# A change to a kernel

A Trainium2 kernel in Tile. Each change is traced through the code before it is run; then its result is given, and at the end why.

## The inputs

From the reference program:

~~~python
kernel_name = 'mk_adj_preln_d1_adj_256_c98efe'
def setup_inputs(seed: int = 0):
    np.random.seed(seed)
    _w = jnp.asarray
    def _rec_inputs():
        import jax
        import jax.numpy as jnp
        _gk = jax.random.key(seed)
        x = 7.22e-05 + 1 * jax.random.normal(jax.random.fold_in(_gk, 1), (32, 512, 256), jnp.float32)
        _w = (1.0 + jnp.arange(512, dtype=jnp.float32)) ** -0.5
        _w = _w / _w.mean()
        _pij = jnp.clip(0.0625 * _w[:, None] * _w[None, :], 0.0, 1.0)
        _a = jax.random.uniform(jax.random.fold_in(_gk, 2), (32, 512, 512)) < _pij
        _a = jnp.logical_or(_a, jnp.swapaxes(_a, -1, -2))
        _a = jnp.logical_or(_a, jnp.eye(512, dtype=bool))
        _af = _a.astype(jnp.float32)
        adj = _af
        return x, adj
    x, adj = _rec_inputs()
    def _L0_gnn_setup():
        import jax, jax.numpy as jnp
        import numpy as np
        from jax import lax
        DIM = 256
        EPS = 1e-05
        def _bn(h, g, b, m, v):
            scale = g / jnp.sqrt(v + EPS)
            return h * scale[None, :, None] + (b - m * scale)[None, :, None]
        def _conv1d(h, w, pad):
            return lax.conv_general_dilated(h, w, window_strides=(1,), padding=[(pad, pad)], dimension_numbers=('NCH', 'OIH', 'NCH'))
        key = jax.random.key(seed)
        ks = jax.random.split(key, 16)
        bs, n, d = (16, 2048, DIM)
        s = 0.05
        return {'x': jax.random.normal(ks[0], (bs, n, d), jnp.float32), 'mask': jnp.ones((bs, n, n), jnp.float32), 'w_se': jax.random.normal(ks[1], (3, d), jnp.float32) * s, 'b_se': jnp.zeros((3,), jnp.float32), 'conv1_w': jax.random.normal(ks[2], (d, d, 1), jnp.float32) * s, 'bn1_g': jnp.ones((d,), jnp.float32), 'bn1_b': jnp.zeros((d,), jnp.float32), 'bn1_m': jnp.zeros((d,), jnp.float32), 'bn1_v': jnp.ones((d,), jnp.float32), 'conv2_w': jax.random.normal(ks[3], (d, d, 17), jnp.float32) * s, 'bn2_g': jnp.ones((d,), jnp.float32), 'bn2_b': jnp.zeros((d,), jnp.float32), 'bn2_m': jnp.zeros((d,), jnp.float32), 'bn2_v': jnp.ones((d,), jnp.float32), 'w_msg': jax.random.normal(ks[4], (d, d), jnp.float32) * s, 'b_msg': jnp.zeros((d,), jnp.float32), 'w_ih': jax.random.normal(ks[5], (3 * d, 2 * d), jnp.float32) * s, 'b_ih': jnp.zeros((3 * d,), jnp.float32), 'w_hh': jax.random.normal(ks[6], (3 * d, d), jnp.float32) * s, 'b_hh': jnp.zeros((3 * d,), jnp.float32)}
    _L0_gnn_all = _L0_gnn_setup()
    _L0_gnn_in = {k: v for k, v in _L0_gnn_all.items() if k in ('w_se', 'b_se', 'conv1_w', 'bn1_g', 'bn1_b', 'bn1_m', 'bn1_v', 'conv2_w', 'bn2_g', 'bn2_b', 'bn2_m', 'bn2_v', 'w_msg', 'b_msg', 'w_ih', 'b_ih', 'w_hh', 'b_hh', )}
    del _L0_gnn_all
    return {
        "x": x,
        "adj": adj,
        "L0_gnn_w_se": _L0_gnn_in["w_se"],
        "L0_gnn_b_se": _L0_gnn_in["b_se"],
        "L0_gnn_conv1_w": _L0_gnn_in["conv1_w"],
        "L0_gnn_bn1_g": _L0_gnn_in["bn1_g"],
        "L0_gnn_bn1_b": _L0_gnn_in["bn1_b"],
        "L0_gnn_bn1_m": _L0_gnn_in["bn1_m"],
        "L0_gnn_bn1_v": _L0_gnn_in["bn1_v"],
        "L0_gnn_conv2_w": _L0_gnn_in["conv2_w"],
        "L0_gnn_bn2_g": _L0_gnn_in["bn2_g"],
        "L0_gnn_bn2_b": _L0_gnn_in["bn2_b"],
        "L0_gnn_bn2_m": _L0_gnn_in["bn2_m"],
        "L0_gnn_bn2_v": _L0_gnn_in["bn2_v"],
        "L0_gnn_w_msg": _L0_gnn_in["w_msg"],
        "L0_gnn_b_msg": _L0_gnn_in["b_msg"],
        "L0_gnn_w_ih": _L0_gnn_in["w_ih"],
        "L0_gnn_b_ih": _L0_gnn_in["b_ih"],
        "L0_gnn_w_hh": _L0_gnn_in["w_hh"],
        "L0_gnn_b_hh": _L0_gnn_in["b_hh"],
    }
~~~

## The kernel

This version passes the check below.

~~~python
from contextlib import ExitStack
import concourse.bass as bass
import concourse.tile as tile
from concourse import mybir
from concourse.masks import make_identity
from concourse._compat import with_exitstack
F32 = mybir.dt.float32
AF = mybir.ActivationFunctionType
ALU = mybir.AluOpType
PSUM = bass.MemoryType.PSUM
P = 128
EPS = 1e-5
TAPS = 17
PAD = 8
_VECS = [
    ("bn1_g", 2), ("bn1_b", 2), ("bn1_m", 2), ("bn1_v", 2),
    ("bn2_g", 2), ("bn2_b", 2), ("bn2_m", 2), ("bn2_v", 2),
    ("b_ih", 6), ("b_hh", 6),
]
_COL = {}
_NCOL = 0
for _n, _w in _VECS:
    _COL[_n] = _NCOL
    _NCOL += _w
from itertools import islice
G = 4
U = 29
V = U + 1
Q = 18
TURNED = 8
LEAD = 9
ORDER = (3, 0, 4, 2, 1)
GSCALE = (0.5, -0.5, -1.0 / 6.0, 1.0 / 6.0, 1.0)
@with_exitstack
def kernel_body(
    ctx: ExitStack,
    tc: tile.TileContext,
    x: bass.AP,
    adj: bass.AP,
    vecs: bass.AP,
    b_se: bass.AP,
    b_msg: bass.AP,
    w_se: bass.AP,
    w_msg: bass.AP,
    conv1_w: bass.AP,
    conv2_w: bass.AP,
    w_ih: bass.AP,
    w_hh: bass.AP,
    out: bass.AP,
):
    nc = tc.nc
    B, N, D = x.shape
    NT = N // P
    ND = D // P
    NG = B // G
    NR = ND * G
    NU = G * U
    NH = ND * NU
    NZ = 2 * NH
    RV = NR * V
    const = ctx.enter_context(tc.tile_pool(name="const", bufs=1))
    front = ctx.enter_context(tc.tile_pool(name="front", bufs=2))
    cv = ctx.enter_context(tc.tile_pool(name="cv", bufs=1))
    dram = ctx.enter_context(tc.tile_pool(name="dram", bufs=1, space=bass.MemoryType.DRAM))
    cps = ctx.enter_context(tc.tile_pool(name="cps", bufs=2, space=PSUM))
    bps = ctx.enter_context(tc.tile_pool(name="bps", bufs=1, space=PSUM))
    acc = ctx.enter_context(tc.tile_pool(name="acc", bufs=2, space=PSUM))
    gps = ctx.enter_context(tc.tile_pool(name="gps", bufs=3, space=PSUM))
    ctx.enter_context(tc.manual_schedule())
    late = None
    now = 10.0
    def elements(t):
        n = 1
        for k in t.shape[1:]:
            n *= k
        return n
    class Engine:
        def __init__(self, engine, fixed, each):
            self.engine, self.fixed, self.each, self.free = engine, fixed, each, 0.0
        def behind(self, other):
            self.free = max(self.free, other.free + 0.1)
        def __getattr__(self, name):
            def issue(*tiles, **more):
                size = max(elements(t) for t in tiles if hasattr(t, "shape"))
                self.free = max(self.free, now) + self.fixed + self.each * size
                getattr(self.engine, name)(*tiles, **more)
            return issue
    dve, act = Engine(nc.vector, 0.12, 0.00108), Engine(nc.scalar, 0.16, 0.0009)
    def matmul(ps, lhsT, rhs, **more):
        nonlocal now
        now += max(0.22, elements(ps) / 600.0)
        nc.tensor.matmul(ps, lhsT, rhs, **more)
    def turn(ps, a):
        nonlocal now
        now += 0.11
        nc.tensor.transpose(ps, a, ident)
    def matmul_sum(ps, pairs):
        for i, (lhsT, rhs) in enumerate(pairs):
            matmul(ps, lhsT, rhs, start=(i == 0), stop=(i == len(pairs) - 1))
    def bank():
        return gps.tile([P, N], F32, name="ps_g")
    LATER = []
    def later(t, f):
        LATER.append((t, f))
    def settle():
        while LATER:
            LATER.pop(0)[1]()
    XS, HT, HB, HR, HG, XN, XR = {}, {}, {}, {}, {}, {}, {}
    NORMS, NORM_AT = {}, {}
    HD = {b: dram.tile([P, ND, N], F32, name=f"hd{b}") for b in range(B)}
    ND_ = {(b, d): dram.tile([P, N], F32, name=f"nd{b}_{d}") for b in range(B) for d in range(ND)}
    begun = 0
    def fetch(b, xs=None):
        XS[b] = front.tile([P, NT, D], F32, name="x_sb", bufs=2) if xs is None else xs
        nc.sync.dma_start(XS[b], x[b].rearrange("(c p) d -> p c d", p=P))
    def load(b, xs=None):
        if b not in XS:
            fetch(b, xs)
        NORMS[b] = norm(b)
        NORM_AT[b] = now + 7.0 if b >= G else 0.0
    def load_row(b):
        HR[b] = front.tile([P, ND, N], F32, name="hT", bufs=2)
        nc.sync.dma_start(HR[b], HD[b])
    def load_graph(b):
        if b < B and b not in HG and begun > b:
            HG[b] = front.tile([P, ND, N], F32, name="hTg", bufs=1)
            nc.sync.dma_start(HG[b], HD[b])
    def load_gates(b):
        if b >= B or b in HB:
            return
        HB[b] = late.tile([P, ND, N], F32, name="hTb", bufs=2)
        nc.sync.dma_start(HB[b], HD[b])
    def load_sums(b, d):
        if b < B and (b, d) not in XN:
            XN[b, d] = late.tile([P, N], F32, name="xnb", bufs=2)
            nc.sync.dma_start(XN[b, d], ND_[b, d])
    fetch(0)
    vec = const.tile([P, _NCOL], F32)
    nc.sync.dma_start(vec, vecs)
    w1 = const.tile([P, ND, D], F32)
    nc.sync.dma_start(w1, conv1_w)
    prep_ctx = ExitStack()
    prep = prep_ctx.enter_context(tc.tile_pool(name="prep", bufs=1))
    wraw = prep.tile([P, ND, 2, 3, 3, D], F32)
    nc.gpsimd.memset(wraw[:, :, 0, 0, 0, :], 0.0)
    wflat = wraw.rearrange("p i a b c o -> p i (a b c) o")
    wmsg = const.tile([P, ND, D + 3], F32)
    nc.sync.dma_start(wmsg[:, :, :D], w_msg)
    nc.sync.dma_start(wmsg[:, :, D:], w_se)
    bmsg = const.tile([P, D + 3], F32)
    nc.sync.dma_start(bmsg[:, :D], b_msg.to_broadcast([P, D]))
    nc.sync.dma_start(bmsg[:, D:], b_se.rearrange("k o -> o k").to_broadcast([P, 3]))
    ident = const.tile([P, P], F32)
    make_identity(nc, ident)
    mhalf = const.tile([P, 4], F32)
    nc.gpsimd.memset(mhalf, -0.5)
    def rsqrt(dst, var):
        n = dst.shape[-1]
        t = front.tile([P, 4], F32, name="veps")
        dve.tensor_scalar(t[:, :n], var, EPS, None, op0=ALU.add)
        nc.gpsimd.tensor_tensor(dst, t[:, :n], mhalf[:, :n], op=ALU.pow)
    def bn_affine(name):
        g, bb, m, v = (vec[:, _COL[f"{name}_{k}"] : _COL[f"{name}_{k}"] + ND] for k in "gbmv")
        sc = const.tile([P, ND], F32, name=f"{name}_scale")
        sh = const.tile([P, ND], F32, name=f"{name}_shift")
        rs = front.tile([P, ND], F32, name="bn_rs")
        rsqrt(rs, v)
        dve.tensor_tensor(sc, g, rs, op=ALU.mult)
        t = front.tile([P, ND], F32, name="bn_t")
        dve.tensor_tensor(t, m, sc, op=ALU.mult)
        dve.tensor_tensor(sh, bb, t, op=ALU.subtract)
        return sc, sh
    h1 = const.tile([P, Q, NR, V], F32)
    for q, v in ((slice(0, LEAD), slice(0, 1)), (slice(Q - 1, Q), slice(V - 2, V - 1)), (slice(0, Q), slice(V - 1, V))):
        nc.gpsimd.memset(h1[:, q, :, v], 0.0)
    class Graphs:
        def __init__(self):
            self.masks, self.asked = {}, 0
            self.aug = front.tile([P, NT, 5], F32, name="aug", bufs=1)
            self.augr = front.tile([P, NT, 4, 32], F32, name="augr", bufs=1)
            self.augl = front.tile([P, NT, 32], F32, name="augl", bufs=1)
            nc.gpsimd.memset(self.aug, 1.0)
            nc.gpsimd.memset(self.augr, 0.0)
            nc.gpsimd.memset(self.augl, -1.0)
            self.left = front.tile([P, P], F32, name="left", bufs=1)
            self.right = front.tile([P, N], F32, name="right", bufs=1)
        def ask(self, more):
            for k in range(self.asked, min(self.asked + more, NT * B)):
                b, c = k // NT, k % NT
                m = self.masks[b, c] = front.tile([P, N], F32, name="m_sb", bufs=3)
                rows = adj[b].rearrange("(k i) m -> i k m", i=32)
                if b < TURNED:
                    nc.sync.dma_start(m, adj[b, c * P : (c + 1) * P, :])
                for g in range(P // 32 if b >= TURNED else 0):
                    at = c * P + 32 * g
                    nc.sync.dma_start(
                        m[32 * g : 32 * g + 32, :].rearrange("i (k j) -> i k j", j=32),
                        rows[:, :, at : at + 32],
                    )
                self.asked = k + 1
    gr = Graphs()
    def norm(b):
        xs = XS[b]
        st = front.tile([P, NT, 6], F32, name="st")
        mv = front.tile([P, NT, 2], F32, name="mv")
        for c in range(NT):
            dve.bn_stats(st[:, c, :], xs[:, c, :])
            dve.bn_aggr(mv[:, c, :], st[:, c, :])
            if c % 2:
                yield 0.0
        rstd = front.tile([P, NT], F32, name="rstd")
        rsqrt(rstd, mv[:, :, 1])
        yield dve.free + 1.5
        shift = front.tile([P, NT], F32, name="shift")
        dve.scalar_tensor_tensor(
            shift, mv[:, :, 0], -1.0, rstd, op0=ALU.mult, op1=ALU.mult
        )
        yield dve.free + 0.2
        for c in range(NT):
            act.activation(
                xs[:, c, :], xs[:, c, :], AF.Identity, bias=shift[:, c : c + 1],
                scale=rstd[:, c : c + 1],
            )
            if c % 2:
                yield act.free + 0.2
    def norm_some(b):
        if now < NORM_AT[b]:
            return False
        NORM_AT[b] = next(NORMS[b], NORM_AT[b])
        if NORMS[b].gi_frame is None:
            del NORMS[b]
        return True
    def norm_t(b, d):
        xn = XS[b]
        if d == 0:
            HT[b] = front.tile([P, ND, N], F32, name="hT", bufs=2)
        ps = bank()
        for c in range(NT):
            turn(ps[:, c * P : (c + 1) * P], xn[:, c, d * P : (d + 1) * P])
        act.activation(HT[b][:, d, :], ps, AF.Relu)
        if d == ND - 1:
            XS.pop(b)
            nc.scalar.dma_start(HD[b], HT[b])
    def conv1(b, o):
        hT = HT[b] if b < G else HR[b]
        ps = bank()
        matmul_sum(ps, [(w1[:, i, o * P : (o + 1) * P], hT[:, i, :]) for i in range(ND)])
        r, h = o * G + b % G, V - 2
        blocks = ps[:, : Q * h].rearrange("p (v q) -> p q v", q=Q)
        for dst, src in (
            (h1[:, LEAD:, r, :h], blocks[:, :LEAD, :]),
            (h1[:, :LEAD, r, 1 : h + 1], blocks[:, LEAD:, :]),
            (h1[:, LEAD : LEAD + N - Q * h, r, h], ps[:, Q * h :]),
        ):
            act.activation(
                dst, src, AF.Relu, bias=bn1_sh[:, o : o + 1], scale=bn1_sc[:, o : o + 1],
            )
    def fives(src, n, new):
        flat = src.rearrange("p q e -> p (q e)")
        def get(k, some=n):
            return src[:, k : k + 3 * some - 2 : 3, :]
        def sub(dst, a, b):
            some = n if a < 3 else n - 1
            dve.tensor_tensor(dst[:, :some, :], get(a, some), get(b, some), op=ALU.subtract)
            if a > 2:
                at = [src[:, 3 * n - 3 + b, :], flat[:, (b - 3) * RV + 1 : (b - 2) * RV + 1]]
                dve.tensor_tensor(
                    dst[:, some, :], flat[:, (a - 3) * RV + 1 : (a - 2) * RV + 1], at[b > 2],
                    op=ALU.subtract,
                )
        def less2(dst, a, b):
            dve.scalar_tensor_tensor(dst, a, -2.0, b, op0=ALU.mult, op1=ALU.add)
        d1 = new()
        sub(d1, 3, 1)
        yield d1
        for a, b in ((2, 0), (4, 2)):
            t = new()
            sub(t, a, b)
            yield None
            if b == 0:
                less2(t, t, d1)
            else:
                less2(t, d1, t)
            yield t
        f2 = new()
        sub(f2, 3, 2)
        yield None
        t = new()
        sub(t, 2, 1)
        yield None
        less2(t, t, f2)
        yield t
        less2(f2, get(1), f2)
        yield f2
    def operands():
        for x1 in fives(
            h1.rearrange("p q r v -> p q (r v)"), 6,
            lambda: cv.tile([P, 6, RV], F32, name="x1", bufs=3),
        ):
            yield None
            if x1 is not None:
                yield from fives(x1, 2, lambda: cv.tile([P, 2, RV], F32, name="x2", bufs=6))
    def ends(x2):
        xd = cv.tile([P, 2, RV], F32, name="xd", bufs=2)
        d0 = x2[:, 0, :]
        d02 = bass.AP(d0.tensor, d0.offset, [d0.ap[0], (1, 2), (1, RV)])
        dve.tensor_tensor(
            xd, d02, x2[:, 1:2, :].to_broadcast([P, 2, RV]), op=ALU.subtract
        )
        return xd
    WD = [dram.tile([P, 3, ND, D], F32, name=f"wd{n}") for n in range(25)]
    def taps_of(get, new, inplace):
        t = new()
        dve.scalar_tensor_tensor(t, get(1), 2.0, get(0), op0=ALU.mult, op1=ALU.add)
        dve.scalar_tensor_tensor(t, get(2), 4.0, t, op0=ALU.mult, op1=ALU.add)
        yield t
        yield get(0)
        yield get(2)
        t = new()
        dve.tensor_tensor(t, get(0), get(1), op=ALU.subtract)
        dve.tensor_tensor(t, t, get(2), op=ALU.add)
        yield t
        s = t if inplace else new()
        dve.scalar_tensor_tensor(s, get(1), 2.0, t, op0=ALU.mult, op1=ALU.add)
        yield s
    WS, W_AT = [], []
    def new_w():
        return cv.tile([P, 3, ND, D], F32, name="w", bufs=3)
    def weights_first():
        outer = [
            taps_of(
                lambda k, i=i: wraw[:, i, :, :, k, :],
                lambda i=i: prep.tile([P, 2, 3, D], F32, name=f"g{i}", bufs=1),
                True,
            )
            for i in range(ND)
        ]
        for j1 in ORDER:
            g = []
            for o in outer:
                g.append(next(o))
                yield 0.0
            inner = [
                taps_of(
                    lambda k, i=i: g[i][:, :, k, :],
                    lambda i=i: prep.tile([P, 2, D], F32, name=f"gg{i}", bufs=2),
                    False,
                )
                for i in range(ND)
            ]
            for j2 in ORDER:
                gg = []
                for i in range(ND):
                    gg.append(next(inner[i]))
                    yield 0.0
                yield dve.free + 0.1
                w = new_w()
                for i in range(ND):
                    act.activation(
                        w[:, :2, i, :], gg[i], AF.Copy, scale=GSCALE[j1] * GSCALE[j2]
                    )
                nc.scalar.dma_start(WD[len(WS)][:, :2], w[:, :2])
                WS.append(w)
                W_AT.append(act.free + 0.2)
                yield 0.0
    def weights_again(m):
        w = new_w()
        k = 2 if m < 50 else 3
        nc.sync.dma_start(w[:, :k], WD[m % 25][:, :k])
        WS.append(w)
        W_AT.append(now + 6.0)
    def third_weight(m):
        w = WS[m]
        dve.tensor_tensor(w[:, 2], w[:, 0], w[:, 1], op=ALU.add)
        nc.gpsimd.dma_start(WD[m % 25][:, 2], w[:, 2])
    SUMS = []
    def sum_all():
        while SUMS:
            SUMS.pop(0)()
        settle()
    def summed(g):
        y = None
        def add(dst, a, b, op=ALU.add):
            SUMS.append(lambda: dve.tensor_tensor(dst, a, b, op=op))
        def copy(dst, src, scale):
            SUMS.append(lambda: later(
                dve.free + 0.1, lambda: act.activation(dst, src, AF.Copy, scale=scale)
            ))
        def more(dst, a, k, b, op=ALU.add):
            SUMS.append(
                lambda: dve.scalar_tensor_tensor(dst, a, k, b, op0=ALU.mult, op1=op)
            )
        def both(dst, got):
            ps, mid = got
            if mid is None:
                act.activation(dst, ps, AF.Copy)
                return
            dve.tensor_tensor(
                dst.rearrange("p (h n) -> p h n", h=2), ps.rearrange("p (h n) -> p h n", h=2),
                mid[:, None, :].to_broadcast([P, 2, NH]), op=ALU.add,
            )
        for j1 in ORDER:
            got = yield
            n3 = cv.tile([P, NZ], F32, name="n", bufs=3)
            both(n3, got)
            got = yield
            sum_all()
            z = cv.tile([P, 3, NZ], F32, name="z")
            zends = z[:, 0:3:2, :]
            both(z[:, 0, :], got)
            add(z[:, 0, :], z[:, 0, :], n3)
            got = yield
            both(z[:, 2, :], got)
            more(z[:, 2, :], n3, 4.0, z[:, 2, :])
            got = yield
            n2 = cv.tile([P, NZ], F32, name="n", bufs=3)
            both(n2, got)
            got = yield
            n1 = cv.tile([P, NZ], F32, name="n1")
            both(n1, got)
            add(n2, n1, n2, ALU.subtract)
            more(n1, n1, 2.0, n2, ALU.subtract)
            add(zends, zends, n1[:, None, :].to_broadcast([P, 2, NZ]))
            more(z[:, 1, :], n3, 2.0, n2)
            if j1 == 3:
                y = cv.tile([P, 3, 3, NZ], F32, name="y")
                copy(y[:, :, 0], z, 1.0)
                copy(y[:, :, 1], z, 2.0)
                copy(y[:, :, 2], z, 4.0)
            elif j1 in (0, 4):
                add(y[:, :, j1 // 2], y[:, :, j1 // 2], z)
            else:
                for f in range(3):
                    add(y[:, :, f], y[:, :, f], z, ALU.subtract if (f, j1) == (1, 2) else ALU.add)
        SUMS.append(lambda: EVAC.extend(
            (y, b, o) for b in range(g * G, (g + 1) * G) for o in range(ND)
        ))
        yield
    EVAC = []
    def evacuate():
        y, b, o = EVAC[0]
        if b >= G and b - G not in gated or act.free > now + 0.3:
            return False
        EVAC.pop(0)
        act.behind(dve)
        if o == 0:
            XC[b] = late.tile([P, ND, Q * U], F32, name="xconv", bufs=4)
        c = o * NU + b % G * U
        act.activation(
            XC[b][:, o, :].rearrange("p (u h k) -> p k h u", h=2, k=9),
            y.rearrange("p e f (h n) -> p (e f) h n", h=2)[:, :, :, c : c + U],
            AF.Identity, bias=bn2_sh[:, o : o + 1], scale=bn2_sc[:, o : o + 1],
        )
        if o == ND - 1:
            evacuated[b] = act.free + 0.2
        return True
    AHEAD = 3
    XC, evacuated, gated = {}, {}, set()
    X2, X_AT, XD = [], [], {}
    at_product = 0
    freed, made, made_at = -1, 0, 0.0
    def all_operands():
        for _ in range(NG):
            yield from operands()
    xs = all_operands()
    def operand_some():
        nonlocal freed
        if len(X2) >= min(at_product + 1 + AHEAD, 25 * NG) or len(X2) >= 25 * made:
            return False
        if len(X2) == 25 * (made - 1) and now < made_at:
            return False
        got = next(xs)
        if got is not None:
            X2.append(got)
            X_AT.append(dve.free + 0.2)
            if len(X2) % 25 == 21:
                freed = len(X2) // 25
        return True
    prepare, prepare_at = weights_first(), 16.0
    def prepare_some():
        nonlocal prepare_at
        if len(WS) >= 25 or len(WS) >= at_product + 3 or now < prepare_at:
            return False
        prepare_at = next(prepare)
        return True
    def convolution():
        nonlocal at_product
        def sides(t, first=0):
            return t.rearrange("p (r v) -> p r v", v=V)[:, :, first : first + U]
        def product(ps, *terms):
            for o in range(ND):
                matmul_sum(
                    ps[:, o * NU : (o + 1) * NU].rearrange("p (b u) -> p b u", u=U),
                    [
                        (w[:, k, i, o * P : (o + 1) * P], rows[:, i * G : (i + 1) * G, :])
                        for k, rows in terms
                        for i in range(ND)
                    ],
                )
        for g in range(NG):
            sums = summed(g)
            next(sums)
            done = None
            for n in range(25):
                at_product = m = 25 * g + n
                if n == 5:
                    yield lambda: not EVAC
                while 25 <= len(WS) < min(m + 3, 25 * NG):
                    weights_again(len(WS))
                if m == 24:
                    late_pools()
                yield lambda: len(X2) > m and len(WS) > m
                if 25 <= m + 1 < 50:
                    third_weight(m + 1)
                for k in (m, m + 1):
                    if 25 <= k < len(X2) and k not in XD:
                        XD[k] = ends(X2[k])
                        X_AT[k] = dve.free + 0.2
                yield max(X_AT[m], W_AT[m])
                w, x2 = WS[m], X2[m]
                ps = cps.tile([P, N], F32, name="ps_c")[:, :NZ]
                if g == 0:
                    d0, d1, d2 = sides(x2[:, 0, :]), sides(x2[:, 1, :]), sides(x2[:, 0, :], 1)
                    product(ps[:, :NH], (0, d0), (1, d1))
                    if done is not None:
                        sums.send(done)
                    yield now
                    product(ps[:, NH:], (0, d1), (1, d2))
                    mid = None
                else:
                    psb = bps.tile([P, N], F32, name="ps_b")[:, :NH]
                    product(psb, (2, sides(x2[:, 1, :])))
                    mid = cv.tile([P, NH], F32, name="mid", bufs=2)
                    act.activation(mid, psb, AF.Copy)
                    if done is not None:
                        sums.send(done)
                    yield now
                    for k in range(2):
                        product(ps[:, k * NH : (k + 1) * NH], (k, sides(XD[m][:, k, :])))
                    del XD[m]
                WS[m] = X2[m] = None
                done = ps, mid
                at_product = m + 1
                yield now
            sums.send(done)
    def late_pools():
        nonlocal late, wih, whh
        prep_ctx.close()
        late = ctx.enter_context(tc.tile_pool(name="late", bufs=1))
        whh = late.tile([P, ND, 3 * D], F32, name="whh")
        wih = late.tile([P, 2 * ND, 3 * D], F32, name="wih")
        nc.sync.dma_start(whh, w_hh)
        nc.sync.dma_start(wih, w_ih)
    wih = whh = None
    def messages(b, msg, c):
        ps = bank()[:, : D + 3]
        matmul_sum(ps, [(HG[b][:, i, c * P : (c + 1) * P], wmsg[:, i, :]) for i in range(ND)])
        dve.tensor_tensor(msg[:, c, :], ps[:, :D], bmsg[:, :D], op=ALU.add)
        dve.tensor_tensor(gr.aug[:, c, :3], ps[:, D:], bmsg[:, D:], op=ALU.add)
        if c % 2:
            m = msg[:, c - 1 : c + 1, :]
            later(dve.free + 0.1, lambda: act.activation(m, m, AF.Relu))
    def factors():
        aug, augl = gr.aug, gr.augl
        sq = front.tile([P, NT, 3], F32, name="sq")
        dve.tensor_tensor(sq, aug[:, :, :3], aug[:, :, :3], op=ALU.mult)
        dve.tensor_reduce(aug[:, :, 4:5], sq, axis=mybir.AxisListType.X, op=ALU.add)
        dve.tensor_scalar(augl[:, :, :3], aug[:, :, :3], 2.0, None, op0=ALU.mult)
        dve.tensor_scalar(augl[:, :, 3:4], aug[:, :, 4:5], -1.0, None, op0=ALU.mult)
        dve.tensor_copy(
            gr.augr[:, :, :, :5], aug[:, :, None, :].to_broadcast([P, NT, 4, 5])
        )
    def factors_t():
        ps = bank()
        turn(ps[:, :P], gr.augl.rearrange("p c k -> p (c k)"))
        act.activation(gr.left, ps[:, :P], AF.Copy)
        ps = bank()
        for c in range(NT):
            turn(ps[:, c * P : (c + 1) * P], gr.augr[:, c].rearrange("p r k -> p (r k)"))
        act.activation(gr.right, ps, AF.Copy)
    def kernel_exp(at):
        nonlocal now
        pss = [bps.tile([P, N], F32, name="ps_b"), bank(), bank(), bank()]
        for c in range(NT):
            k = slice(32 * c, 32 * c + 5)
            nc.tensor.matmul(
                pss[c], gr.left[k, :], gr.right[k, :], start=True, stop=True,
                tile_position=(32 * c, 0),
            )
        now += 1.15
        for c in range(NT):
            act.activation(at[:, c, :], pss[c], AF.Exp)
    def masked(b, at, c):
        if b < TURNED:
            m, ps = gr.masks.pop((b, c)), bank()
            for k in range(NT):
                turn(ps[:, k * P : (k + 1) * P], m[:, k * P : (k + 1) * P])
            part = at[:, :, c * P : (c + 1) * P]
            dve.tensor_tensor(part, ps.rearrange("p (k n) -> p k n", k=NT), part, op=ALU.mult)
            gr.ask(1)
            return
        dve.transpose(gr.right, gr.masks.pop((b, c)))
        dve.tensor_tensor(at[:, c, :], gr.right, at[:, c, :], op=ALU.mult)
        gr.ask(1)
    def gather(b, msg, at, d):
        ps = bank()
        matmul_sum(ps, [(msg[:, c, d * P : (d + 1) * P], at[:, c, :]) for c in range(NT)])
        act.activation(gr.right, ps, AF.Copy)
        nc.scalar.dma_start(ND_[b, d], gr.right)
    def finish(b, o_sb, c):
        ps = bank()
        for j in range(2):
            for d in range(ND):
                at = (j * ND + d) * P
                turn(ps[:, at : at + P], o_sb[:, d, (c + j) * P : (c + j + 1) * P])
        y = XR.pop((b, c))
        dve.tensor_tensor(y, ps.rearrange("p (j d) -> p j d", j=2), y, op=ALU.add)
        nc.sync.dma_start(out[b].rearrange("(c p) d -> p c d", p=P)[:, c : c + 2, :], y)
    def load_res(b):
        for c in range(0, NT, 2):
            XR[b, c] = late.tile([P, 2, D], F32, name="res", bufs=2)
            nc.sync.dma_start(XR[b, c], x[b].rearrange("(c p) d -> p c d", p=P)[:, c : c + 2, :])
    def begin(b):
        nonlocal begun
        yield lambda: b not in NORMS
        yield NORM_AT[b]
        for d in range(ND):
            norm_t(b, d)
            if d == ND - 1:
                begun = b + 1
                later_b = b + 4 if b < 2 else b + 2 if b >= G else B
                if later_b < B:
                    load(later_b)
            yield now
    def rows(b):
        nonlocal made, made_at
        for o in range(ND):
            conv1(b, o)
            if o == ND - 1 and b % G == G - 1:
                made, made_at = b // G + 1, act.free + 0.2
            yield now
        HT.pop(b, None)
    def graph(b):
        yield lambda: begun > b
        if b not in HG:
            load_graph(b)
            yield now + 9.0
        msg = front.tile([P, NT, D], F32, name="msg", bufs=1)
        for c in range(NT):
            messages(b, msg, c)
            yield now
        factors()
        load_graph(b + 1)
        yield dve.free + 0.2
        factors_t()
        if b < 1:
            yield lambda: begun >= G
        yield act.free + 0.3
        at = front.tile([P, NT, N], F32, name="at", bufs=1)
        kernel_exp(at)
        yield act.free + 0.2
        for n in range(NT):
            masked(b, at, n)
            if n < NT - 1:
                yield dve.free - 0.4
        settle()
        yield dve.free + 0.2
        for d in range(ND):
            gather(b, msg, at, d)
            yield now
    def gates(b):
        load_gates(b)
        load_sums(b, 0)
        load_sums(b, 1)
        hT = HB[b]
        o_sb = late.tile([P, ND, N], F32, name="o_sb")
        x_in = []
        def cols(o, g):
            return slice(g * D + o * P, g * D + (o + 1) * P)
        def products(ps, o, g, first, last, of, then=None):
            sources = ((whh, 0), (wih, 0), (wih, ND))
            for k in range(first, last):
                w, at = sources[k]
                for i in range(ND):
                    matmul(
                        ps, w[:, at + i, cols(o, g)], hT[:, i, :] if k == 0 else x_in[2 * k - 2 + i],
                        start=(k == of[0] and i == 0), stop=(k == of[1] and i == ND - 1),
                    )
                if k == last - 1 and then is not None:
                    then()
                yield now
        def residual():
            xconv = XC.pop(b)[:, :, :N]
            dve.tensor_tensor(xconv, xconv, hT, op=ALU.add)
            yield dve.free + 0.1
            act.activation(xconv, xconv, AF.Relu)
            x_in.extend([xconv[:, i, :] for i in range(ND)] + [XN[b, d] for d in range(ND)])
        def mix_last(r, z, o):
            t = o_sb[:, o, :]
            dve.tensor_tensor(t, hT[:, o, :], r, op=ALU.subtract)
            dve.tensor_tensor(t, z, t, op=ALU.mult)
            dve.tensor_tensor(t, r, t, op=ALU.add)
            if o == ND - 1:
                unfinished[b] = o_sb
                load_res(b)
                load_sums(b + 1, 0)
                load_sums(b + 1, 1)
        for o in range(ND):
            r = z = None
            def reset():
                nonlocal r
                settle()
                r = late.tile([P, N], F32, name="r")
                act.activation(r, ps_r, AF.Sigmoid, bias=brz[:, o : o + 1])
            def reset_hidden():
                dve.scalar_tensor_tensor(
                    r, ps_h, vec[:, _COL["b_hh"] + 2 * ND + o : _COL["b_hh"] + 2 * ND + o + 1], r,
                    op0=ALU.add, op1=ALU.mult,
                )
            def update():
                nonlocal z
                z = late.tile([P, N], F32, name="z")
                act.activation(z, ps_z, AF.Sigmoid, bias=brz[:, ND + o : ND + o + 1])
            def mix():
                dve.tensor_tensor(r, ps_n, r, op=ALU.add)
                later(dve.free + 0.1, lambda r=r, o=o: act.activation(
                    r, r, AF.Tanh,
                    bias=vec[:, _COL["b_ih"] + 2 * ND + o : _COL["b_ih"] + 2 * ND + o + 1],
                ))
                later(dve.free + 1.0, lambda r=r, z=z, o=o: mix_last(r, z, o))
            ps_r = acc.tile([P, N], F32, name="ps_acc")
            if o == 0:
                yield lambda: b in evacuated
                yield evacuated[b]
                yield from residual()
                yield from products(ps_r, o, 0, 0, 1, (0, 2))
                yield act.free + 0.2
            else:
                yield from products(ps_r, o, 0, 0, 1, (0, 2))
            yield from products(ps_r, o, 0, 1, 3, (0, 2), reset)
            ps_h = acc.tile([P, N], F32, name="ps_acc")
            yield from products(ps_h, o, 2, 0, 1, (0, 0), reset_hidden)
            ps_z = acc.tile([P, N], F32, name="ps_acc")
            yield from products(ps_z, o, 1, 0, 3, (0, 2), update)
            if o == 0:
                load_gates(b + 1)
            ps_n = acc.tile([P, N], F32, name="ps_acc")
            yield from products(ps_n, o, 2, 1, 3, (1, 2), mix)
        gated.add(b)
    unfinished = {}
    def all_finishes():
        for b in range(B):
            yield lambda: b in unfinished
            yield max(dve.free, now + 6.0)
            for c in range(0, NT, 2):
                finish(b, unfinished[b], c)
                yield now
    bn1_sc, bn1_sh = bn_affine("bn1")
    bn2_sc, bn2_sh = bn_affine("bn2")
    brz = const.tile([P, 2 * ND], F32)
    dve.tensor_tensor(
        brz, vec[:, _COL["b_ih"] : _COL["b_ih"] + 2 * ND], vec[:, _COL["b_hh"] : _COL["b_hh"] + 2 * ND],
        op=ALU.add,
    )
    turn_of = 0
    def sum_some():
        if not SUMS:
            return False
        SUMS.pop(0)()
        return True
    def norm_ahead(early=0.45):
        for b in list(NORMS):
            if (b < G or clock["conv"] >= (b - G) / G - early) and norm_some(b):
                return True
        return False
    def background():
        nonlocal turn_of
        if norm_ahead(0.25):
            return True
        near = at_product + 2
        if len(X2) < near and operand_some() or len(WS) < near and prepare_some() or sum_some():
            return True
        for _ in range(3):
            turn_of += 1
            if (operand_some, norm_ahead, prepare_some)[turn_of % 3]():
                return True
        return False
    def fill():
        while LATER and LATER[0][0] <= now:
            LATER.pop(0)[1]()
        if EVAC:
            evacuate()
        while dve.free < now + 0.5 and background():
            pass
    def all_graphs():
        for b in range(B):
            yield from graph(b)
    def all_begins():
        for b in range(G, B):
            yield lambda: b in XS and not rows_wait
            yield from begin(b)
    rows_wait = False
    def all_rows():
        nonlocal rows_wait
        for b in range(B):
            if b < G:
                yield from begin(b)
                yield act.free + 0.2
            else:
                yield lambda: freed >= b // G - 1 and begun > b
                rows_wait = True
                load_row(b)
                yield now + 6.0
            yield from rows(b)
            rows_wait = False
    def all_gates():
        yield lambda: late is not None
        for b in range(B):
            yield from gates(b)
    streams = {
        "finish": (all_finishes(), 1e9, -2.0),
        "rows": (all_rows(), 1e9, -2.0),
        "begins": (all_begins(), 4.2, -0.15),
        "graphs": (all_graphs(), 49.0, 0.0),
        "conv": (convolution(), 66.0, 0.0),
        "gates": (all_gates(), 125.0, 1.2),
    }
    clock = {name: at for name, (_, _, at) in streams.items()}
    ready = {name: 0.0 for name in streams}
    hold = {name: None for name in streams}
    load(0)
    load(1)
    spare = front.tile([P, NT, N], F32, name="at", bufs=1).rearrange("p c (k d) -> p (c k) d", d=D)
    for b in (2, 3):
        load(b, spare[:, (b - 2) * NT : (b - 1) * NT, :])
    for k0, k1 in ((0, 9), (9, TAPS)):
        for c in range(ND):
            nc.sync.dma_start(wflat[:, c, k0 + 1 : k1 + 1, :], conv2_w[:, c, k0:k1, :])
    gr.ask(3)
    while streams:
        names = [k for k in streams if hold[k] is None or hold[k]()]
        able = [k for k in names if ready[k] <= now]
        if not able:
            now += 0.25
            assert now < 1e4
            fill()
            continue
        name = min(able, key=lambda k: clock[k])
        hold[name], began = None, now
        got = next(streams[name][0], None)
        if got is None:
            del streams[name]
        elif callable(got):
            hold[name] = got
        else:
            ready[name] = got
        if name == "conv":
            clock[name] = at_product / 25 - max(0, at_product - 25 * (NG - 1)) * 0.004
        elif got is not None:
            clock[name] += (now - began) / streams[name][1]
        fill()
_OUT = ((32, 512, 256), "float32")
_L = "L0_gnn_"
def _rows(a):
    import numpy as _np
    a = _np.asarray(a)
    return _np.ascontiguousarray(a.reshape((-1, P) + a.shape[1:]).swapaxes(0, 1))
def kernel(**inputs):
    import numpy as _np
    import concourse.bacc as _bacc
    import concourse.tile as _tile
    from concourse import mybir as _mybir
    from concourse.bass_utils import run_bass_kernel_spmd as _run
    given = {k: _np.asarray(v) for k, v in inputs.items()}
    par = {k[len(_L):]: v for k, v in given.items() if k.startswith(_L)}
    sent = {
        "x": given["x"],
        "adj": given["adj"],
        "vecs": _np.concatenate([par[n].reshape(-1, P).T for n, _ in _VECS], axis=1),
        "b_se": par["b_se"].reshape(3, 1),
        "b_msg": par["b_msg"].reshape(1, -1),
        "w_se": _rows(par["w_se"].T),
        "w_msg": _rows(par["w_msg"].T),
        "conv1_w": _rows(par["conv1_w"][:, :, 0].T),
        "conv2_w": _rows(par["conv2_w"].transpose(1, 2, 0)),
        "w_ih": _rows(par["w_ih"].T),
        "w_hh": _rows(par["w_hh"].T),
    }
    nc = _bacc.Bacc("TRN2", target_bir_lowering=False, num_devices=1)
    arrays, args = {}, []
    for name, a in sent.items():
        a = _np.ascontiguousarray(a)
        arrays[f"in_{name}_dram"] = a
        args.append(nc.dram_tensor(f"in_{name}_dram", a.shape, _mybir.dt.from_np(a.dtype), kind="ExternalInput").ap())
    shape, dtype = _OUT
    args.append(nc.dram_tensor("out_0_dram", shape, _mybir.dt.from_np(_np.dtype(dtype)), kind="ExternalOutput").ap())
    with _tile.TileContext(nc) as tc:
        kernel_body(tc, *args)
    r = _run(nc, [arrays], core_ids=[0])
    return r.results[0]["out_0_dram"]
~~~

## The check

Each version is built for the chip and then run in the instruction-level simulator with its race detector on. The run must end, and the outputs must be finite and agree with the reference within bounds. A version can fail by a data race, a semaphore race, a deadlock, NaN or inf, wrong values, a read of memory that it has not written, or a refusal by the build. The simulator fills memory that was never written with NaN and refuses most reads of bytes that still belong to an earlier tile. Tile gives a tile its slot at its first write; tiles of one tag take their slots in the order in which the code first writes them, while other ready work may be reordered; a deadlock over slots is found when the kernel is built. The race detector takes semaphore waits and drains, with what follows from them, as order. Queue order serves between TensorE's matmuls and transposes, except in the row-tile case below; on another engine it does not order a compute instruction's write after an earlier compute instruction's read, whatever the distance. It also counts as data races, when nothing orders them, two engines on one PSUM bank and 32-partition quadrant, reads included; two matmuls from different row tiles of one tiling mode into one bank and quadrant; and two Pool instructions in which different Q7 cores both read or both write the same 16 partitions, the cores being counted from each operand's start partition. A wait on an engine's compute instruction covers its earlier compute instructions. Most reads of SBUF or PSUM bytes last written under another tensor's name are refused, padding included.

## Change 1, to the kernel above

~~~diff
--- before.py
+++ after.py
@@ -69,6 +69,7 @@
     ctx.enter_context(tc.manual_schedule())
     late = None
     now = 10.0
+    LAG = 0.6
     def elements(t):
         n = 1
         for k in t.shape[1:]:
@@ -102,6 +103,7 @@
     LATER = []
     def later(t, f):
         LATER.append((t, f))
+        LATER.sort(key=lambda e: e[0])
     def settle():
         while LATER:
             LATER.pop(0)[1]()
@@ -222,7 +224,7 @@
                 scale=rstd[:, c : c + 1],
             )
             if c % 2:
-                yield act.free + 0.2
+                yield act.free + LAG
     def norm_some(b):
         if now < NORM_AT[b]:
             return False
@@ -361,7 +363,7 @@
                     )
                 nc.scalar.dma_start(WD[len(WS)][:, :2], w[:, :2])
                 WS.append(w)
-                W_AT.append(act.free + 0.2)
+                W_AT.append(act.free + LAG)
                 yield 0.0
     def weights_again(m):
         w = new_w()
@@ -369,10 +371,15 @@
         nc.sync.dma_start(w[:, :k], WD[m % 25][:, :k])
         WS.append(w)
         W_AT.append(now + 6.0)
+    thirds = set()
     def third_weight(m):
+        if m in thirds:
+            return
+        thirds.add(m)
         w = WS[m]
         dve.tensor_tensor(w[:, 2], w[:, 0], w[:, 1], op=ALU.add)
         nc.gpsimd.dma_start(WD[m % 25][:, 2], w[:, 2])
+        W_AT[m] = dve.free + LAG
     SUMS = []
     def sum_all():
         while SUMS:
@@ -433,16 +440,15 @@
                 for f in range(3):
                     add(y[:, :, f], y[:, :, f], z, ALU.subtract if (f, j1) == (1, 2) else ALU.add)
         SUMS.append(lambda: EVAC.extend(
-            (y, b, o) for b in range(g * G, (g + 1) * G) for o in range(ND)
+            (dve.free + 0.3, y, b, o) for b in range(g * G, (g + 1) * G) for o in range(ND)
         ))
         yield
     EVAC = []
     def evacuate():
-        y, b, o = EVAC[0]
-        if b >= G and b - G not in gated or act.free > now + 0.3:
+        t, y, b, o = EVAC[0]
+        if now < t or b >= G and b - G not in gated or act.free > now + 0.3:
             return False
         EVAC.pop(0)
-        act.behind(dve)
         if o == 0:
             XC[b] = late.tile([P, ND, Q * U], F32, name="xconv", bufs=4)
         c = o * NU + b % G * U
@@ -452,7 +458,7 @@
             AF.Identity, bias=bn2_sh[:, o : o + 1], scale=bn2_sc[:, o : o + 1],
         )
         if o == ND - 1:
-            evacuated[b] = act.free + 0.2
+            evacuated[b] = act.free + LAG
         return True
     AHEAD = 3
     XC, evacuated, gated = {}, {}, set()
@@ -472,7 +478,7 @@
         got = next(xs)
         if got is not None:
             X2.append(got)
-            X_AT.append(dve.free + 0.2)
+            X_AT.append(dve.free + LAG)
             if len(X2) % 25 == 21:
                 freed = len(X2) // 25
         return True
@@ -510,13 +516,16 @@
                 if m == 24:
                     late_pools()
                 yield lambda: len(X2) > m and len(WS) > m
-                if 25 <= m + 1 < 50:
+                if 25 <= m + 1 < 50 and W_AT[m + 1] <= now:
                     third_weight(m + 1)
                 for k in (m, m + 1):
                     if 25 <= k < len(X2) and k not in XD:
                         XD[k] = ends(X2[k])
-                        X_AT[k] = dve.free + 0.2
+                        X_AT[k] = dve.free + LAG
                 yield max(X_AT[m], W_AT[m])
+                if 25 <= m < 50:
+                    third_weight(m)
+                    yield W_AT[m]
                 w, x2 = WS[m], X2[m]
                 ps = cps.tile([P, N], F32, name="ps_c")[:, :NZ]
                 if g == 0:
@@ -559,7 +568,7 @@
         dve.tensor_tensor(gr.aug[:, c, :3], ps[:, D:], bmsg[:, D:], op=ALU.add)
         if c % 2:
             m = msg[:, c - 1 : c + 1, :]
-            later(dve.free + 0.1, lambda: act.activation(m, m, AF.Relu))
+            later(dve.free + 0.3, lambda: act.activation(m, m, AF.Relu))
     def factors():
         aug, augl = gr.aug, gr.augl
         sq = front.tile([P, NT, 3], F32, name="sq")
@@ -605,8 +614,9 @@
     def gather(b, msg, at, d):
         ps = bank()
         matmul_sum(ps, [(msg[:, c, d * P : (d + 1) * P], at[:, c, :]) for c in range(NT)])
-        act.activation(gr.right, ps, AF.Copy)
-        nc.scalar.dma_start(ND_[b, d], gr.right)
+        sums = gr.right if d == 0 else at[:, 0, :]
+        act.activation(sums, ps, AF.Copy)
+        nc.scalar.dma_start(ND_[b, d], sums)
     def finish(b, o_sb, c):
         ps = bank()
         for j in range(2):
@@ -617,7 +627,7 @@
         dve.tensor_tensor(y, ps.rearrange("p (j d) -> p j d", j=2), y, op=ALU.add)
         nc.sync.dma_start(out[b].rearrange("(c p) d -> p c d", p=P)[:, c : c + 2, :], y)
     def load_res(b):
-        for c in range(0, NT, 2):
+        for c in range(0, NT if b < B else 0, 2):
             XR[b, c] = late.tile([P, 2, D], F32, name="res", bufs=2)
             nc.sync.dma_start(XR[b, c], x[b].rearrange("(c p) d -> p c d", p=P)[:, c : c + 2, :])
     def begin(b):
@@ -637,7 +647,7 @@
         for o in range(ND):
             conv1(b, o)
             if o == ND - 1 and b % G == G - 1:
-                made, made_at = b // G + 1, act.free + 0.2
+                made, made_at = b // G + 1, act.free + LAG
             yield now
         HT.pop(b, None)
     def graph(b):
@@ -651,20 +661,20 @@
             yield now
         factors()
         load_graph(b + 1)
-        yield dve.free + 0.2
+        yield dve.free + LAG
         factors_t()
         if b < 1:
             yield lambda: begun >= G
-        yield act.free + 0.3
+        yield act.free + LAG
         at = front.tile([P, NT, N], F32, name="at", bufs=1)
         kernel_exp(at)
-        yield act.free + 0.2
+        yield act.free + 0.3
         for n in range(NT):
             masked(b, at, n)
             if n < NT - 1:
-                yield dve.free - 0.4
+                yield dve.free - 0.2
         settle()
-        yield dve.free + 0.2
+        yield dve.free + LAG
         for d in range(ND):
             gather(b, msg, at, d)
             yield now
@@ -692,9 +702,15 @@
         def residual():
             xconv = XC.pop(b)[:, :, :N]
             dve.tensor_tensor(xconv, xconv, hT, op=ALU.add)
-            yield dve.free + 0.1
+            yield dve.free + 0.3
             act.activation(xconv, xconv, AF.Relu)
             x_in.extend([xconv[:, i, :] for i in range(ND)] + [XN[b, d] for d in range(ND)])
+        def mix_next(r, z, o):
+            act.activation(
+                r, r, AF.Tanh,
+                bias=vec[:, _COL["b_ih"] + 2 * ND + o : _COL["b_ih"] + 2 * ND + o + 1],
+            )
+            later(act.free + 0.3, lambda: mix_last(r, z, o))
         def mix_last(r, z, o):
             t = o_sb[:, o, :]
             dve.tensor_tensor(t, hT[:, o, :], r, op=ALU.subtract)
@@ -702,9 +718,6 @@
             dve.tensor_tensor(t, r, t, op=ALU.add)
             if o == ND - 1:
                 unfinished[b] = o_sb
-                load_res(b)
-                load_sums(b + 1, 0)
-                load_sums(b + 1, 1)
         for o in range(ND):
             r = z = None
             def reset():
@@ -723,18 +736,17 @@
                 act.activation(z, ps_z, AF.Sigmoid, bias=brz[:, ND + o : ND + o + 1])
             def mix():
                 dve.tensor_tensor(r, ps_n, r, op=ALU.add)
-                later(dve.free + 0.1, lambda r=r, o=o: act.activation(
-                    r, r, AF.Tanh,
-                    bias=vec[:, _COL["b_ih"] + 2 * ND + o : _COL["b_ih"] + 2 * ND + o + 1],
-                ))
-                later(dve.free + 1.0, lambda r=r, z=z, o=o: mix_last(r, z, o))
+                later(dve.free + 0.3, lambda r=r, z=z, o=o: mix_next(r, z, o))
+                if o == ND - 1:
+                    load_sums(b + 1, 0)
+                    load_sums(b + 1, 1)
             ps_r = acc.tile([P, N], F32, name="ps_acc")
             if o == 0:
                 yield lambda: b in evacuated
                 yield evacuated[b]
                 yield from residual()
                 yield from products(ps_r, o, 0, 0, 1, (0, 2))
-                yield act.free + 0.2
+                yield act.free + LAG
             else:
                 yield from products(ps_r, o, 0, 0, 1, (0, 2))
             yield from products(ps_r, o, 0, 1, 3, (0, 2), reset)
@@ -751,10 +763,11 @@
     def all_finishes():
         for b in range(B):
             yield lambda: b in unfinished
-            yield max(dve.free, now + 6.0)
+            yield dve.free + LAG
             for c in range(0, NT, 2):
                 finish(b, unfinished[b], c)
                 yield now
+            load_res(b + 1)
     bn1_sc, bn1_sh = bn_affine("bn1")
     bn2_sc, bn2_sh = bn_affine("bn2")
     brz = const.tile([P, 2 * ND], F32)
@@ -790,7 +803,7 @@
             LATER.pop(0)[1]()
         if EVAC:
             evacuate()
-        while dve.free < now + 0.5 and background():
+        while dve.free < now + 1.5 and background():
             pass
     def all_graphs():
         for b in range(B):
@@ -805,7 +818,7 @@
         for b in range(B):
             if b < G:
                 yield from begin(b)
-                yield act.free + 0.2
+                yield act.free + LAG
             else:
                 yield lambda: freed >= b // G - 1 and begun > b
                 rows_wait = True
@@ -815,6 +828,7 @@
             rows_wait = False
     def all_gates():
         yield lambda: late is not None
+        load_res(0)
         for b in range(B):
             yield from gates(b)
     streams = {
@@ -823,7 +837,7 @@
         "begins": (all_begins(), 4.2, -0.15),
         "graphs": (all_graphs(), 49.0, 0.0),
         "conv": (convolution(), 66.0, 0.0),
-        "gates": (all_gates(), 125.0, 1.2),
+        "gates": (all_gates(), 125.0, 1.25),
     }
     clock = {name: at for name, (_, _, at) in streams.items()}
     ready = {name: 0.0 for name in streams}
~~~

### Trace

1. The hunks in order.
- `LAG = 0.6` is added, and `LATER` is sorted by time.
- Several waits of 0.2 or 0.3 become `LAG`: norm, weights, operands, rows, graph and gates.
- `third_weight` is made once-only and sets `W_AT[m]`. It touches `w[:, 2]` (tag "w", 3 slots) and `WD[..][:, 2]`.
- `EVAC` entries carry a time, and `act.behind(dve)` goes.
- `gather` stores its d = 1 sums in `at[:, 0, :]`.
- `load_res` moves to `all_finishes` and the start of `all_gates` (tag "res", 2 slots). `load_sums` moves to `mix` (tag "xnb", 2 slots).
- Tanh and the last mix become a nested pair of later calls.
- The lookahead in `fill` grows from 0.5 to 1.5. The gates clock starts at 1.25.

2. `third_weight`. At m = 25, either trip 24 called it (if `W_AT[25] <= now`) or the new `if 25 <= m < 50:` does, before `product(psb, (2, ...))`. At m = 49 the second form covers it, and m = 50 loads three parts. Slot m-1 is retaken by the load of m+2, after the products of m-1 and the store to `WD` were written. `W_AT[25]` needs 26 entries when m = 24. The loop `while 25 <= len(WS) < min(m + 3, ...)` supplies them if 25 weights exist by then, which the old `WS[m]` access needed too. The larger lookahead makes weights earlier in the clock, so this place is not made worse.

3. `gather`, d = 1. Does Copy overwrite an operand of its own matmuls? Copy reads `ps`, so it follows the four matmuls that read `at`, and Tile tracks that. The next graph's "at" tile waits for the DMA that reads `at[:, 0, :]`. Shape [128, 512] F32 in SBUF is legal for ScalarE.

4. Gates. `mix` runs after the last `ps_n` matmul was written, so both "xnb" tiles have had their last reader when `load_sums(b + 1, ...)` takes the slots. The nested later call is drained by `while LATER:` in `settle`, called in `reset` before the new `r`. For "res", `finish` pops both tiles and writes their stores before `load_res(b + 1)`. For b = 31 the guard gives `range(0, 0, 2)`. `load_res(0)` comes after `late is not None`. These close.

5. Operands. The bound `at_product + 1 + AHEAD` still holds X2 to four unused entries, in 6 slots. The swapped pair (f2 allocated fourth, yielded fifth) reaches allocation m+4 when m is a multiple of 5. That needs the slot of allocation m-1 or m-2, which are products m-2 and m-1 and already written. Closed by the bound, whatever the lookahead.

6. Norm tiles. Is there a similar bound on norms? "mv" comes from `front` with 2 slots, and four norms are live at the start: 0, 1, 2 and 3. `norm_ahead` walks `list(NORMS)` and passes over any norm whose time has not come (`if now < NORM_AT[b]: return False`). Only timing limits how many are open, and `while dve.free < now + 1.5 and background()` changed that timing.

7. The startup by hand. `now` is 10. The two `bn_affine` calls make eight DVE operations of about 0.122 and `brz` one of 0.124, so `dve.free` = 11.10. A pair of norm chunks costs 2 × (0.396 + 0.126) = 1.046; `rsqrt` costs 0.124. Rows, graphs, conv and gates are all held, `operand_some` returns False since `made` is 0, and `prepare_at` is 16. So `now` moves by 0.25 and only norms run:
- now 10.0: 11.10 < 11.5, norm 0 chunks 0 and 1, free 12.15.
- now 10.75: norm 0 chunks 2 and 3, free 13.19.
- now 11.75: norm 0 `rsqrt`, free 13.32; `yield dve.free + 1.5` sets `NORM_AT[0]` = 14.82. 13.32 is not below 13.25.
- now 12.0: norm 0 is not due, norm 1 first pair, free 14.36.
- now 13.0: norm 1 second pair, free 15.41.
- now 14.0: 15.41 < 15.5, norm 1 `rsqrt`, free 15.53, `NORM_AT[1]` = 17.03.
- now 14.25: 15.53 < 15.75. Norm 0 is due at 14.82, norm 1 at 17.03; both return False. Norm 2 starts and writes `bn_stats` and `bn_aggr(mv[:, c, :], ...)` on a third "mv" tile.

8. What that third tile needs. The two slots belong to mv0 and mv1. mv0 has a reader not yet written: the `shift` operation `dve.scalar_tensor_tensor(shift, mv[:, :, 0], ...)` of norm 0, which comes only at now ≥ 14.82, later on the same VectorE stream. Likewise mv1's shift is still to come. So `bn_aggr` of norm 2 waits for mv0's release, and the release waits for an operation behind it on VectorE. The Trainium skill states that VectorE is strict FIFO, so nothing behind can pass it. Could the builder move the shift forward? The body enters `tc.manual_schedule()`, and the hand-timed clocks show that the written order is the meant order. The builder's own code is not printed, so this rests on that line.

9. The same clock with 0.5, as a comparison. The norm 0 `rsqrt` falls at now 12.75, again `NORM_AT[0]` = 14.82. The norm 1 pairs fall at 13.0 and 14.0, giving free 15.41. The next slot for work is now 15.0, where norm 0 is due and writes its shift. Norm 2 starts at 15.25, after mv0's last reader. So the old lookahead kept the order legal and the new one breaks it at the very first norms.

10. Remaining places. `evacuate` with its time still empties before `n == 5` passes. "z" and "n1" are guarded by `sum_all` with `settle`, and `y` by them together with the hold at `n == 5`. Conv's `ps_c` tiles are consumed one trip later, inside 2 slots. The sort of `LATER` keeps equal times in order.

11. Weighing: steps 2 to 5 and 10 leave nothing. The "mv" slot cycle of step 8 follows from numbers fixed in the code and is met in the first few microseconds of the schedule. The forecast is a deadlock over slots found when the kernel is built; the doubt left is whether the builder may hoist the shift.

Verdict before the run: it deadlocks (chance of passing: 14 in 100).

### Result

The version deadlocked.

~~~text
DeadlockException: Deadlock detected!
Tile mv_303 (needed by I-305, InstBNStatsAggregate from kernel.py::87) is waiting for a slot of tag 'mv' (without tag= or offset=, a tile's tag is its name) of pool 'front' (bufs=2); all of that tag's slots are held by mv_275, mv_289.
Tile x_sb_373 (needed by I-374, InstDMACopy from kernel.py::117) is waiting for a slot of tag 'x_sb' (without tag= or offset=, a tile's tag is its name) of pool 'front' (bufs=2); all of that tag's slots are held by x_sb_176, x_sb_259.
If the tiles on a line above must be live at the same time, raise bufs= for their tag or give some of them another tag.
  line 911, in kernel: with _tile.TileContext(nc) as tc:
~~~

## Trying a fix

Step 8 found it: mv_303, wanted by I-305, is norm 2's third "mv"; mv_275 and mv_289 await the shifts of norms 0 and 1. x_sb_373 waits behind them. "rstd" and "shift" share the slip; at most four batches stay loaded, so four slots each suffice.

~~~diff
--- before.py
+++ after.py
@@ -205,5 +205,5 @@
         xs = XS[b]
         st = front.tile([P, NT, 6], F32, name="st")
-        mv = front.tile([P, NT, 2], F32, name="mv")
+        mv = front.tile([P, NT, 2], F32, name="mv", bufs=4)
         for c in range(NT):
             dve.bn_stats(st[:, c, :], xs[:, c, :])
@@ -211,8 +211,8 @@
             if c % 2:
                 yield 0.0
-        rstd = front.tile([P, NT], F32, name="rstd")
+        rstd = front.tile([P, NT], F32, name="rstd", bufs=4)
         rsqrt(rstd, mv[:, :, 1])
         yield dve.free + 1.5
-        shift = front.tile([P, NT], F32, name="shift")
+        shift = front.tile([P, NT], F32, name="shift", bufs=4)
         dve.scalar_tensor_tensor(
             shift, mv[:, :, 0], -1.0, rstd, op0=ALU.mult, op1=ALU.mult
~~~

Norms 0 to 3 start together, and each later load follows an XS.pop, so four slots cover every open norm. "st" stays at two, because an unfinished statistics phase is always due and is served first. The cost is six small tiles, 192 bytes per partition when padded, against about 2,300 bytes left by a hand total of roughly 210,500 of about 212,800. The remaining doubt is a second fault later in the long, retimed schedule. Chance of passing: 73 in 100.

The patched version passed the check.

The run confirms that four slots for "mv", "rstd" and "shift" let the build finish and the outputs agree; it was not run on a chip. The patch cures the fault for the check and gives up six small tiles, no overlap. The hunks for "rstd" and "shift" were not tested alone, and the message names neither tag. The last readers of "shift" are the activations of `norm` on ScalarE, and the first write of "rstd" is the `pow` on GpSimd, so a third tile of either is not caught in the VectorE cycle of "mv" by itself. Enlarging them is a precaution. On "st", "is served first" is loose: an older due norm may go before it, but a later one may not. Limiting how many norms are open, in `norm_ahead`, is another place to mend.

## Why change 1 failed

A first write that needs a held slot never gets it when the last reader of the tile in that slot must come after that write. Here both stand on one in-order engine with the reader behind; a chain of waits through other engines can close the same cycle. The rule comes from Tile's slots, taken in written order, and from `tc.manual_schedule()`, which holds VectorE to the written order. No code bound protected "mv": with 0.5 only timing wrote norm 0's shift before norm 2 began.

On a chip. The build stops while the instructions are being ordered, so no program exists and nothing reaches a chip.

The trace in hindsight. The forecast was right. Steps 6 to 8 decided it: the unbounded walk over open norms, the clock run by hand, and the third `mv` tile. Recounted, 11.10, 12.15, 13.19, 13.32, 14.36, 15.41 and 15.53 hold, as do the deferrals 14.82 and 17.03. Step 9 holds too; it leaves out that norm 1's `rsqrt` comes at 15.25 just before norm 2 starts, which changes nothing.

Step 8 rested partly on an assumption, that the unprinted builder would not hoist the shift; the message bears it out. The closures in steps 2 to 5 and 10 agree with the patched version, which keeps those lines and passes.

To carry over. When a change widens the lookahead of a hand-timed scheduler, count how many generators can be open at once against `bufs` of each tag they hold across a yield. Run the first trips by the clock, and ask whether a code bound or only timing writes the last reader before the next tile.
